# A change to a kernel

A Trainium2 kernel in Tile for eight cores. Each change is traced through the code before it is run; then its result is given, and at the end why.

## The inputs

From the reference program:

~~~python
kernel_name = 'mk_xattn_ffn_d1_seqx_r4_9a0e3e'
~~~

The reference program's inputs, by name, type and shape, before any split over the cores:

~~~text
x: bfloat16 [1, 2048, 256]
ctx_512: bfloat16 [1, 1601, 128]
L0_xattn_Wq: bfloat16 [256, 256]
L0_xattn_Wkv: bfloat16 [512, 128]
L0_xattn_Wo: bfloat16 [256, 256]
L0_ffn_kernel_router_DE: bfloat16 [256, 8]
L0_ffn_kernel_gating_EDF: bfloat16 [8, 256, 512]
L0_ffn_kernel_up_EDF: bfloat16 [8, 256, 512]
L0_ffn_kernel_down_EFD: bfloat16 [8, 512, 256]
~~~

## The kernel

This version passes the check below.

~~~python
import contextlib
import numpy as np
import concourse.bass as bass
from concourse import mybir
from concourse.masks import make_identity
from concourse.kernels.custom_comms.mesh import tile_mesh_allgather_device
F32 = mybir.dt.float32
BF = mybir.dt.bfloat16
ACT = mybir.ActivationFunctionType
ALU = mybir.AluOpType
T = 256
QB = 64
NB = T // QB
S = 1601
NJ = 12
E = 8
FF = 512
def input_shard_spec():
    return {"x": (None, ("core_a", "core_b", "hbm"), None)}
def _consts():
    c = np.zeros((128, 436), np.float32)
    p = np.arange(128)
    c[:, 0] = (p // 16) % 2 == 0
    c[:, 1] = (p // 16) % 2 == 1
    for h in range(8):
        c[:, 2 + h] = p // 16 == h
        c[:, 18 + 8 + h] = p // 16 == h
    for h in range(16):
        c[h, 34 + h % 2] = 1.0
        a = 164 + (h // 2) * 34 + (h % 2) * 17
        c[h, a:a + 17] = 1.0
    c[:, 36:164] = np.eye(128)
    return c
def kernel(tc, ins, outs):
    nc = tc.nc
    x_d = ins["x"][0]
    z_d = ins["ctx_512"][0]
    wq_d, wkv_d, wo_d = ins["L0_xattn_Wq"], ins["L0_xattn_Wkv"], ins["L0_xattn_Wo"]
    wr_d = ins["L0_ffn_kernel_router_DE"]
    wg_d, wu_d, wd_d = (ins["L0_ffn_kernel_gating_EDF"], ins["L0_ffn_kernel_up_EDF"],
                        ins["L0_ffn_kernel_down_EFD"])
    out_d = outs[0][0]
    const_d = nc.inline_tensor(_consts(), name="kconsts")
    with contextlib.ExitStack() as st:
        cp = st.enter_context(tc.sbuf_pool(name="cp", bufs=1))
        wk = st.enter_context(tc.sbuf_pool(name="wk", bufs=2))
        ptp = st.enter_context(tc.sbuf_pool(name="ptp", bufs=12))
        ps_s = st.enter_context(tc.psum_pool(name="ps_s", bufs=2))
        ps_o = st.enter_context(tc.psum_pool(name="ps_o", bufs=1))
        ps_g = st.enter_context(tc.psum_pool(name="ps_g", bufs=2))
        ps_m = st.enter_context(tc.psum_pool(name="ps_m", bufs=1))
        ET = mybir.EngineType
        st.enter_context(tc.manual_schedule(engines={ET.PE, ET.Activation, ET.DVE}))
        cst = cp.tile([128, 436], F32, name="cst")
        x_sb = cp.tile([128, 2, 256], BF, name="x_sb")
        z_sb = cp.tile([128, 13, 128], BF, name="z_sb")
        z64 = cp.tile([128, 128], BF, name="z64")
        wkv_sb = cp.tile([128, 4, 128], BF, name="wkv_sb")
        wq_sb = cp.tile([128, 2, 256], BF, name="wq_sb")
        wo_sb = cp.tile([128, 2, 256], BF, name="wo_sb")
        xr = x_d.rearrange("(t p) d -> p t d", p=128)
        wkvr = wkv_d.rearrange("(o p) l -> p o l", p=128)
        nc.sync.dma_start(out=x_sb[:, 0], in_=xr[:, 0])
        nc.scalar.dma_start(out=wkv_sb[:, 0], in_=wkvr[:, 0])
        nc.sync.dma_start(out=z_sb[:, 0:4, :], in_=z_d[0:512, :].rearrange("(p j) l -> p j l", p=128))
        nc.scalar.dma_start(out=wq_sb[:], in_=wq_d.rearrange("(o p) i -> p o i", p=128))
        nc.sync.dma_start(out=cst[:, 0:36], in_=const_d[:, 0:36])
        nc.sync.dma_start(out=z_sb[:, 4:12, :], in_=z_d[512:1536, :].rearrange("(p j) l -> p j l", p=128))
        nc.sync.dma_start(out=wkv_sb[:, 1:4], in_=wkvr[:, 1:4])
        nc.sync.dma_start(out=x_sb[:, 1], in_=xr[:, 1])
        nc.sync.dma_start(out=z64[0:64, :], in_=z_d[1536:1600, :])
        nc.sync.dma_start(out=z64[64:128, :], in_=z_d[1536:1600, :])
        nc.sync.dma_start(out=z_sb[0:1, 12, :], in_=z_d[1600:1601, :])
        nc.sync.dma_start(out=cst[:, 36:436], in_=const_d[:, 36:436])
        nc.sync.dma_start(out=wo_sb[:], in_=wo_d.rearrange("(o p) i -> p o i", p=128))
        x_res = cp.tile([64, NB, 256], BF, name="x_res")
        nc.sync.dma_start(out=x_res[:], in_=x_d.rearrange("(b p) d -> p b d", p=64))
        wr_b = cp.tile([128, 2, 8], BF, name="wr_b")
        nc.sync.dma_start(out=wr_b[:], in_=wr_d.rearrange("(k p) e -> p k e", p=128))
        wg = cp.tile([128, E, 2, FF], BF, name="wg")
        wu = cp.tile([128, E, 2, FF], BF, name="wu")
        wd = cp.tile([128, E, 4, 256], BF, name="wd")
        for e in range(E):
            nc.sync.dma_start(out=wg[:, e], in_=wg_d[e].rearrange("(k p) f -> p k f", p=128))
            nc.sync.dma_start(out=wu[:, e], in_=wu_d[e].rearrange("(k p) f -> p k f", p=128))
            nc.sync.dma_start(out=wd[:, e], in_=wd_d[e].rearrange("(f p) d -> p f d", p=128))
        zz = cp.tile([128, 512], BF, name="zz")
        nc.vector.memset(zz[:], 0.0)
        def warm(n, w=512):
            dum = ps_g.tile([128, 512], F32, name="dum", tag="g")
            for _ in range(n):
                nc.tensor.matmul(dum[:, 0:w], zz[:, 0:128], zz[:, 0:w])
        warm(5)
        tb = cp.tile([1, 1], F32, name="tb")
        nc.scalar.activation(tb[:], zz[0:1, 0:1], ACT.Exp)
        identb = cp.tile([128, 128], BF, name="identb")
        make_identity(nc, identb[:])
        ident = cst[:, 36:164]
        nhalf = cp.tile([128, 2], F32, name="nhalf")
        nc.gpsimd.memset(nhalf[:], -0.5)
        onesb = cp.tile([64, 128], BF, name="onesb")
        nc.gpsimd.memset(onesb[:], 1.0)
        V = cp.tile([128, NJ, 16, 17], BF, name="V")
        VL = cp.tile([128, 4, 2, 34], BF, name="VL")
        v1r = cp.tile([1, 16, 17], BF, name="v1r")
        def rstd_of(mv, n, w, out):
            ve = wk.tile([128, 2], F32, name="ve")
            nc.vector.tensor_scalar(ve[0:n, 0:w], mv, 1e-5, None, ALU.add)
            nc.gpsimd.tensor_tensor(out, ve[0:n, 0:w], nhalf[0:n, 0:w], ALU.pow)
        vcopy = nc.vector.tensor_copy
        acopy = nc.scalar.copy
        xn = cp.tile([128, 2, 256], BF, name="xn")
        ln = []
        for t in range(2):
            st1 = cp.tile([128, 6], F32, name=f"st1{t}")
            mv1 = cp.tile([128, 2], F32, name=f"mv1{t}")
            rs1 = cp.tile([128, 1], F32, name=f"rs1{t}")
            ln.append((st1, mv1, rs1))
        def ln_a(t):
            st1, mv1, rs1 = ln[t]
            nc.vector.bn_stats(st1[:], x_sb[:, t, :])
            nc.vector.bn_aggr(mv1[:], st1[:])
            rstd_of(mv1[:, 1:2], 128, 1, rs1[:])
        def ln_b(t):
            st1, mv1, rs1 = ln[t]
            nc.vector.tensor_scalar(xn[:, t, :], x_sb[:, t, :], mv1[:, 0:1], rs1[:], ALU.subtract, ALU.mult)
        wkvT = cp.tile([128, 512], BF, name="wkvT")
        wqT = cp.tile([128, 2, 256], BF, name="wqT")
        zT = cp.tile([128, 13 * 128], BF, name="zT")
        zT1 = cp.tile([128, 1], BF, name="zT1")
        KT = [cp.tile([128, 13 * 128], BF, name=f"KT{u}") for u in range(2)]
        K1 = [cp.tile([128, 1], F32, name=f"K1{u}") for u in range(2)]
        xnT = cp.tile([128, 2, 256], BF, name="xnT")
        Qp = [cp.tile([128, 2, T], BF, name=f"Qp{u}") for u in range(2)]
        Qz = [cp.tile([128, 4, 2, T], BF, name=f"Qz{u}") for u in range(2)]
        for u in range(2):
            nc.gpsimd.memset(Qz[u][:], 0.0)
        def ztrans(c, eng):
            pz = ps_g.tile([128, 512], BF, name="pz", tag="g")
            for i in range(4):
                nc.tensor.transpose(pz[:, i * 128:(i + 1) * 128], z_sb[:, 4 * c + i, :], identb[:])
            eng(zT[:, c * 512:(c + 1) * 512], pz[:])
        def kproj(u, c, eng):
            pk = ps_g.tile([128, 512], F32, name="pk", tag="g")
            nc.tensor.matmul(pk[:], wkvT[:, u * 128:(u + 1) * 128], zT[:, c * 512:(c + 1) * 512])
            eng(KT[u][:, c * 512:(c + 1) * 512], pk[:])
        def vproj(j0, eng):
            pv = ps_g.tile([128, 2, 256], F32, name="pv", tag="g")
            for i in range(2):
                nc.tensor.matmul(pv[:, i, :], zT[:, (j0 + i) * 128:(j0 + i + 1) * 128], wkvT[:, 256:512])
            eng(V[:, j0:j0 + 2, :, 0:16], pv[:].rearrange("p i (h d) -> p i h d", d=16))
        def xtrans(t):
            px = ps_g.tile([128, 2, 128], BF, name="px", tag="g")
            for k in range(2):
                nc.tensor.transpose(px[:, k, :], xn[:, t, k * 128:(k + 1) * 128], identb[:])
            vcopy(xnT[:, :, t * 128:(t + 1) * 128], px[:])
        def qproj(u, t, split):
            ts = slice(t * 128, (t + 1) * 128)
            pqq = ps_g.tile([128, 128], F32, name="pqq", tag="g")
            for k in range(2):
                nc.tensor.matmul(pqq[:], wqT[:, k, u * 128:(u + 1) * 128], xnT[:, k, ts],
                                 start=(k == 0), stop=(k == 1))
            nc.vector.tensor_scalar(Qp[u][:, 0, ts], pqq[:], cst[:, 0:1], None, ALU.mult)
            if split:
                nc.scalar.mul(Qp[u][:, 1, ts], pqq[:], cst[:, 1:2])
            else:
                nc.vector.tensor_scalar(Qp[u][:, 1, ts], pqq[:], cst[:, 1:2], None, ALU.mult)
            for g in range(4):
                rs = slice(32 * g, 32 * g + 32)
                nc.gpsimd.tensor_copy(Qz[u][rs, g, :, ts], Qp[u][rs, :, ts])
        ln_a(0)
        pw = ps_g.tile([128, 128], BF, name="pw", tag="g")
        nc.tensor.transpose(pw[:], wkv_sb[:, 0, :], identb[:])
        acopy(wkvT[:, 0:128], pw[:])
        warm(1)
        pz = ps_g.tile([128, 512], BF, name="pz0", tag="g")
        for i in range(4):
            nc.tensor.transpose(pz[:, i * 128:(i + 1) * 128], z_sb[:, i, :], identb[:])
        acopy(zT[:, 0:256], pz[:, 0:256])
        ln_b(0)
        vcopy(zT[:, 256:512], pz[:, 256:512])
        pq = ps_g.tile([128, 2, 256], BF, name="pq", tag="g")
        for k in range(2):
            for o in range(2):
                nc.tensor.transpose(pq[:, k, o * 128:(o + 1) * 128], wq_sb[:, o, k * 128:(k + 1) * 128], identb[:])
        vcopy(wqT[:], pq[:])
        xtrans(0)
        pk = ps_g.tile([128, 512], F32, name="pk0", tag="g")
        for i in range(2):
            nc.tensor.matmul(pk[:, 256 * i:256 * i + 256], wkvT[:, 0:128], zT[:, 256 * i:256 * i + 256])
        acopy(KT[0][:, 0:512], pk[:])
        qproj(0, 0, False)
        nc.gpsimd.memset(V[:, :, :, 16:17], 1.0)
        nc.gpsimd.memset(VL[:], 0.0)
        nc.gpsimd.memset(VL[0:64, :, 0, :].rearrange("p g (a c) -> p g a c", a=2)[:, :, :, 16:17], 1.0)
        nc.gpsimd.memset(VL[64:128, :, 1, :].rearrange("p g (a c) -> p g a c", a=2)[:, :, :, 16:17], 1.0)
        nc.gpsimd.memset(v1r[:], 1.0)
        wr = cp.tile([128, 2, 8], F32, name="wr")
        nc.gpsimd.tensor_copy(wr[:], wr_b[:])
        woT = cp.tile([128, 2, 256], BF, name="woT")
        wops = []
        for o in range(2):
            for par in range(2):
                wop = cp.tile([128, 8, 16], BF, name=f"wop{o}{par}")
                nc.gpsimd.tensor_copy(wop[:], wo_sb[:, o, :].rearrange("p (r a d) -> p r a d", a=2, d=16)[:, :, par, :])
                wops.append(wop)
        V1 = cp.tile([16, 272], BF, name="V1")
        P1 = cp.tile([16, NB, 2, QB], BF, name="P1")
        kbs = [cp.tile([128, 16], BF, name=f"kb{u}") for u in range(2)]
        def wkv_rest():
            pw = ps_g.tile([128, 384], BF, name="pwr", tag="g")
            for o in range(3):
                nc.tensor.transpose(pw[:, o * 128:(o + 1) * 128], wkv_sb[:, o + 1, :], identb[:])
            vcopy(wkvT[:, 128:512], pw[:])
        def left_t():
            pz = ps_g.tile([128, 256], BF, name="pz3", tag="g")
            nc.tensor.transpose(pz[:, 0:128], z64[:], identb[:])
            nc.tensor.transpose(pz[:, 128:129], z_sb[0:1, 12, :], identb[0:1, 0:1])
            vcopy(zT[:, 1536:1664], pz[:, 0:128])
            vcopy(zT1[:], pz[:, 128:129])
        def left_k():
            for u in range(2):
                pk = ps_g.tile([128, 65], F32, name="pk3", tag="g")
                nc.tensor.matmul(pk[:, 0:64], wkvT[:, u * 128:(u + 1) * 128], zT[:, 1536:1600])
                nc.tensor.matmul(pk[:, 64:65], wkvT[:, u * 128:(u + 1) * 128], zT1[:])
                vcopy(KT[u][:, 1536:1600], pk[:, 0:64])
                vcopy(K1[u][:], pk[:, 64:65])
                nc.vector.tensor_scalar(kbs[u][:], cst[:, 2 + 16 * u:18 + 16 * u], K1[u][:], None, ALU.mult)
        def left_v():
            pv = ps_g.tile([128, 256], F32, name="pv3", tag="g")
            nc.tensor.matmul(pv[:], zT[:, 1536:1664], wkvT[:, 256:512])
            for u in range(2):
                sl = slice(64 * u, 64 * u + 64)
                for a in range(2):
                    vcopy(VL[sl, :, u, 17 * a:17 * a + 16],
                          pv[sl, 128 * u:128 * u + 128].rearrange("p (g a d) -> p g a d", a=2, d=16)[:, :, a, :])
        def left_v1():
            pv1 = ps_g.tile([1, 256], F32, name="pv1", tag="g")
            nc.tensor.matmul(pv1[:], zT1[:], wkvT[:, 256:512])
            vcopy(v1r[:, :, 0:16], pv1[:].rearrange("p (h d) -> p h d", d=16))
        def left_v1b():
            pv1b = ps_g.tile([16, 272], F32, name="pv1b", tag="g")
            nc.tensor.matmul(pv1b[:], onesb[0:1, 0:16], v1r[:].rearrange("p h d -> p (h d)"))
            nc.vector.tensor_tensor(V1[:], pv1b[:], cst[0:16, 164:436], ALU.mult)
        def wo_t(o):
            pw2 = ps_g.tile([128, 2, 128], BF, name="pw2", tag="g")
            for par in range(2):
                nc.tensor.transpose(pw2[:, par, :], wops[2 * o + par][:].rearrange("p r d -> p (r d)"), identb[:])
            vcopy(woT[:, :, o * 128:(o + 1) * 128], pw2[:])
        p1 = cp.tile([16, T], F32, name="p1")
        def key1_s():
            ps1 = ps_g.tile([16, 256], F32, name="ps1", tag="g")
            n = 0
            for u in range(2):
                for par in range(2):
                    nc.tensor.matmul(ps1[:], kbs[u][:], Qp[u][:, par, :], start=(n == 0), stop=(n == 3))
                    n += 1
            nc.scalar.activation(p1[:], ps1[:], ACT.Exp, scale=0.25)
            for par in range(2):
                nc.vector.tensor_scalar(P1[:, :, par, :], p1[:].rearrange("p (b q) -> p b q", b=NB),
                                        cst[0:16, 34 + par:35 + par], None, ALU.mult)
        def prologue_rest():
            for f in (lambda: ztrans(1, vcopy), wkv_rest, lambda: kproj(0, 1, vcopy), lambda: ztrans(2, vcopy),
                      lambda: kproj(0, 2, vcopy), lambda: vproj(0, vcopy), lambda: vproj(2, vcopy),
                      lambda: qproj(1, 0, False), lambda: kproj(1, 0, vcopy), lambda: vproj(4, vcopy),
                      lambda: vproj(6, vcopy), lambda: kproj(1, 1, vcopy), lambda: vproj(8, vcopy),
                      lambda: vproj(10, vcopy), left_t, lambda: kproj(1, 2, vcopy), lambda: ln_a(1),
                      left_k, lambda: ln_b(1), left_v, left_v1, lambda: xtrans(1), left_v1b,
                      lambda: qproj(0, 1, False), lambda: qproj(1, 1, False), lambda: wo_t(0), lambda: wo_t(1),
                      key1_s):
                f()
                yield
        def chain(b, o_ps, ctx):
            r = wk.tile([128, 8], F32, name="r")
            on = wk.tile([128, 8, 16], F32, name="on")
            for a in range(2):
                sl = slice(64 * a, 64 * a + 64)
                nc.vector.reciprocal(r[sl, :], o_ps[sl, :, 17 * a + 16])
                nc.vector.tensor_tensor(on[sl, :, :], o_ps[sl, :, 17 * a:17 * a + 16],
                                        r[sl, :].unsqueeze(2).to_broadcast([64, 8, 16]), ALU.mult)
            yield
            pt = ps_m.tile([128, 128], F32, name="pt", tag="m")
            nc.tensor.transpose(pt[:], on[:].rearrange("p r d -> p (r d)"), ident)
            oT = wk.tile([128, 2, 128], BF, name="oT")
            vcopy(oT[:, 0, :], pt[:])
            nc.vector.tensor_tensor(oT[:, 1, :], pt[:], oT[:, 0, :], ALU.subtract)
            yield
            pw3 = ps_m.tile([64, 256], F32, name="pw3", tag="m")
            n = 0
            for hl in range(2):
                for a in range(2):
                    nc.tensor.matmul(pw3[:], oT[:, hl, 64 * a:64 * a + 64], woT[:, a, :], start=(n == 0), stop=(n == 3))
                    n += 1
            x1 = wk.tile([64, 256], F32, name="x1", bufs=4)
            nc.vector.tensor_tensor(x1[:], pw3[:], x_res[:, b, :], ALU.add)
            st2 = wk.tile([64, 6], F32, name="st2")
            mv2 = wk.tile([64, 2], F32, name="mv2")
            rs2 = wk.tile([64, 1], F32, name="rs2")
            nc.vector.bn_stats(st2[:], x1[:])
            nc.vector.bn_aggr(mv2[:], st2[:])
            rstd_of(mv2[:, 1:2], 64, 1, rs2[:])
            yield
            xn2 = wk.tile([64, 256], F32, name="xn2")
            nc.vector.tensor_scalar(xn2[:], x1[:], mv2[:, 0:1], rs2[:], ALU.subtract, ALU.mult)
            yield
            px2 = ps_m.tile([128, 2, 64], F32, name="px2", tag="m")
            for k in range(2):
                nc.tensor.transpose(px2[:, k, :], xn2[:, k * 128:(k + 1) * 128], cst[0:64, 36:100])
            xT = wk.tile([128, 2, 64], F32, name="xT")
            xTb = wk.tile([128, 2, 64], BF, name="xTb", bufs=4)
            vcopy(xT[:], px2[:])
            vcopy(xTb[:], px2[:])
            yield
            pr = ps_m.tile([64, 8], F32, name="pr", tag="m")
            for k in range(2):
                nc.tensor.matmul(pr[:], xT[:, k, :], wr[:, k, :], start=(k == 0), stop=(k == 1))
            lg = wk.tile([64, 8], F32, name="lg")
            vcopy(lg[:], pr[:])
            m8 = wk.tile([64, 8], F32, name="m8")
            nc.vector.max(m8[:], lg[:])
            nm = wk.tile([64, 1], F32, name="nm")
            nc.vector.tensor_scalar(nm[:], m8[:, 0:1], -1.0, None, ALU.mult)
            yield
            pe = wk.tile([64, 8], F32, name="pe")
            sm = wk.tile([64, 1], F32, name="sm")
            nc.scalar.activation(pe[:], lg[:], ACT.Exp, bias=nm[:], accum_out=sm[:])
            yield
            rr = wk.tile([64, 1], F32, name="rr")
            nc.vector.reciprocal(rr[:], sm[:])
            yield
            ep = wk.tile([64, 8], F32, name="ep")
            nc.scalar.activation(ep[:], pe[:], ACT.Exp, scale=rr[:])
            yield
            me = wk.tile([64, 8], F32, name="me")
            s2 = wk.tile([64, 1], F32, name="s2")
            nc.vector.scalar_tensor_tensor(me[:], lg[:], m8[:, 1:2], ep[:], ALU.is_ge, ALU.mult, accum_out=s2[:])
            r2 = wk.tile([64, 1], F32, name="r2")
            nc.vector.reciprocal(r2[:], s2[:])
            w = wk.tile([64, 8], BF, name="w")
            nc.vector.tensor_scalar(w[:], me[:], r2[:], 0.5, ALU.mult, ALU.mult)
            wdg = wk.tile([64, 8, 64], BF, name="wdg")
            nc.vector.tensor_tensor(wdg[:], identb[0:64, 0:64].unsqueeze(1).to_broadcast([64, 8, 64]),
                                    w[:].unsqueeze(2).to_broadcast([64, 8, 64]), ALU.mult)
            yield
            pwb = ps_m.tile([128, 8, 64], F32, name="pwb", tag="m")
            nc.tensor.matmul(pwb[:].rearrange("p e t -> p (e t)"), onesb[:], wdg[:].rearrange("p e t -> p (e t)"))
            xw = wk.tile([128, 2, 8, 64], BF, name="xw", bufs=4)
            for k in range(2):
                nc.vector.tensor_tensor(xw[:, k], pwb[:], xTb[:, k, :].unsqueeze(1).to_broadcast([128, 8, 64]), ALU.mult)
            ctx.update(x1=x1, xTb=xTb, xw=xw)
            yield
        every = cp.tile([64, NB, 8, 256], BF, name="every")
        class Experts:
            def __init__(self, b, ctx):
                self.b, self.x1, self.xTb, self.xw = b, ctx["x1"], ctx["xTb"], ctx["xw"]
                self.pd = None
                self.next = 0
                self.q_tanh, self.q_prod, self.q_down = [], [], []
            def gate_up(self, half, pool=None):
                if half == 0:
                    if pool is None:
                        self.pg = ps_g.tile([128, 2, 4, 64], F32, name="pg", tag="g")
                    else:
                        self.pg = pool.tile([128, 2, 4, 2, 64], F32, name="pg", tag="s")[:, 0].rearrange(
                            "p (a f) c q -> p a (f c) q", a=2)
                e, pg = self.next, self.pg
                for f in range(4):
                    for k in range(2):
                        if half == 0:
                            nc.tensor.matmul(pg[:, 0, f, :], wg[:, e, k, f * 128:(f + 1) * 128], self.xTb[:, k, :],
                                             start=(k == 0), stop=(k == 1))
                        else:
                            nc.tensor.matmul(pg[:, 1, f, :], wu[:, e, k, f * 128:(f + 1) * 128], self.xw[:, k, e, :],
                                             start=(k == 0), stop=(k == 1))
                if half == 1:
                    self.next += 1
                    self.q_tanh.append((e, pg))
            def tanh(self, it):
                e, pg = it
                th = wk.tile([128, 4, 64], F32, name="th", bufs=3)
                nc.scalar.activation(th[:], pg[:, 0], ACT.Tanh, scale=0.5)
                self.q_prod.append((e, pg, th))
            def prod(self, it):
                e, pg, th = it
                a = wk.tile([128, 4, 64], F32, name="a")
                nc.vector.scalar_tensor_tensor(a[:], th[:], 1.0, pg[:, 0], ALU.add, ALU.mult)
                h = wk.tile([128, 4, 64], BF, name="h", bufs=4)
                nc.vector.tensor_tensor(h[:], a[:], pg[:, 1], ALU.mult)
                self.q_down.append((e, h))
            def down(self, it):
                e, h = it
                if self.pd is None:
                    self.fresh = self.b + 2 not in d_tiles
                    if self.fresh:
                        od = ps_o.tile([128, 400], F32, name="od", tag="o")
                        self.pd = od[:, 272:400].rearrange("p (r c) -> p r c", c=64)
                    else:
                        self.pd = d_tiles[self.b + 2]
                for dd in range(2):
                    for f in range(4):
                        nc.tensor.matmul(self.pd[:, dd, :], wd[:, e, f, dd * 128:(dd + 1) * 128], h[:, f, :],
                                         start=(self.fresh and e == 0 and f == 0 and dd == 0),
                                         stop=(e == E - 1 and f == 3), skip_group_check=True)
                if e == E - 1:
                    fins.append(self.finish())
                    next(fins[-1])
            def idle(self):
                return self.next == E and not (self.q_tanh or self.q_prod or self.q_down)
            def finish(self):
                b = self.b
                ds = wk.tile([128, 2, 64], F32, name="ds")
                vcopy(ds[:], self.pd)
                yield
                pf = ps_m.tile([64, 256], F32, name="pf", tag="m")
                for dd in range(2):
                    nc.tensor.transpose(pf[:, dd * 128:(dd + 1) * 128], ds[:, dd, :], ident)
                Y = wk.tile([64, 256], BF, name="Y")
                nc.vector.tensor_tensor(Y[:], pf[:], self.x1[:], ALU.add)
                tile_mesh_allgather_device(tc, every[:, b], Y[:], "R p f -> S p R f",
                                           replica_groups=[list(range(8))])
                nc.sync.dma_start(out=out_d.rearrange("(r b p) d -> b p r d", r=8, p=64)[b], in_=every[:, b])
                yield
        slots = [(b, s) for b in range(NB) for s in range(25)]
        banks = [(k, g) for k in range(25) for g in range(4)]
        tiles = [banks[i:i + 2] for i in range(0, 100, 2)]
        o_tiles = {}
        d_tiles = {}
        left = {b: 100 for b in range(NB)}
        started = set()
        def scores(tl, full=False):
            ps = ps_s.tile([128, 2, 4, 2, 64], F32, name="ps", tag="s")
            for i in range(4):
                for bi, (k, g) in enumerate(tl):
                    b, s = slots[4 * k + i]
                    rows = slice(32 * g, 32 * g + 32)
                    if full and s < 24:
                        u, j = divmod(s, 12)
                        nc.tensor.matmul(ps[:, bi, i], KT[u][:, j * 128:(j + 1) * 128],
                                         Qz[u][:, g, :, b * QB:(b + 1) * QB])
                    elif full:
                        for u in range(2):
                            nc.tensor.matmul(ps[64 * u:64 * u + 64, bi, i], KT[u][:, 1536:1600],
                                             Qz[u][:, g, :, b * QB:(b + 1) * QB], tile_position=(0, 64 * u))
                    elif s < 24:
                        u, j = divmod(s, 12)
                        nc.tensor.matmul(ps[:, bi, i], KT[u][rows, j * 128:(j + 1) * 128],
                                         Qp[u][rows, :, b * QB:(b + 1) * QB], tile_position=(32 * g, 0))
                    else:
                        for u in range(2):
                            nc.tensor.matmul(ps[64 * u:64 * u + 64, bi, i], KT[u][rows, 1536:1600],
                                             Qp[u][rows, :, b * QB:(b + 1) * QB], tile_position=(32 * g, 64 * u))
            return ps
        def expo(ps):
            pt = ptp.tile([128, 2, 4, 128], BF, name="ptile")
            nc.scalar.activation(pt[:].rearrange("p a b c -> p (a b c)"), ps[:].rearrange("p a b c d -> p (a b c d)"),
                                 ACT.Exp, scale=0.25)
            return pt
        pend = []
        cur_b = [0]
        def av(b, s, g, pslot):
            if b not in o_tiles:
                od = ps_o.tile([128, 400], F32, name="od", tag="o")
                o_tiles[b] = od[:, 0:272].rearrange("p (r c) -> p r c", c=34)
                d_tiles[b] = od[:, 272:400].rearrange("p (r c) -> p r c", c=64)
            o = o_tiles[b]
            first = b not in started
            started.add(b)
            if s < 24:
                u, j = divmod(s, 12)
                pr = 4 * u + g
                nc.tensor.matmul(o[:, pr, :], pslot,
                                 V[:, j, 2 * pr:2 * pr + 2, :].rearrange("p a c -> p (a c)"),
                                 start=first, stop=False, skip_group_check=True)
            else:
                nc.tensor.matmul(o.rearrange("p (u g) c -> p u g c", u=2)[:, :, g, :], pslot,
                                 VL[:, g, :, :], start=False, stop=False, skip_group_check=True)
            left[b] -= 1
            if left[b] == 0:
                nc.tensor.matmul(o.rearrange("p r c -> p (r c)"),
                                 P1[:, b].rearrange("p a q -> p (a q)"),
                                 V1[:], start=False, stop=True, skip_group_check=True)
        def av_push(tl, pt):
            for bi, (k, g) in enumerate(tl):
                for i in range(4):
                    b, s = slots[4 * k + i]
                    pend.append((b, s, g, pt[:, bi, i, :]))
        def av_run():
            b = cur_b[0]
            rest = []
            for it in pend:
                if it[0] == b:
                    av(*it)
                else:
                    rest.append(it)
            pend[:] = rest
            if left[b] == 0:
                block_done(b)
                cur_b[0] = min(b + 1, NB - 1)
        jobs = prologue_rest()
        chains, ffns, fins = [], [], []
        def step(q):
            while q:
                try:
                    next(q[0])
                    return
                except StopIteration:
                    q.pop(0)
        def block_done(b):
            ctx = {}
            def go():
                yield from chain(b, o_tiles[b], ctx)
                ffns.append(Experts(b, ctx))
            c = go()
            next(c)
            chains.append(c)
        def chain_step():
            if chains:
                try:
                    next(chains[0])
                except StopIteration:
                    chains.pop(0)
        n_t = len(tiles)
        pts = []
        credit = 0.0
        na = 0
        for ti in range(n_t + 2):
            x = ffns[0] if ffns and ffns[0].b + 2 in d_tiles else None
            busy = x is not None and x.next < E
            if ti < n_t:
                ps = scores(tiles[ti], full=(ti >= 2 and not busy))
            next(jobs, None)
            n_prod = n_down = 0
            if x is not None:
                n_prod, n_down = len(x.q_prod), len(x.q_down)
                while x.q_tanh:
                    x.tanh(x.q_tanh.pop(0))
            if ti < n_t:
                pts.append((tiles[ti], expo(ps)))
            chain_step()
            step(fins)
            new = False
            if x is not None:
                for _ in range(n_prod):
                    x.prod(x.q_prod.pop(0))
                for _ in range(n_down):
                    x.down(x.q_down.pop(0))
                credit += 0.9
                if x.next < E and credit >= 1.0:
                    new = True
                    credit -= 1.0
                    x.gate_up(0)
            lag = 5 if ti < 12 else max(2, 5 - (ti - 10) // 2)
            while na <= ti - lag:
                av_push(*pts[na])
                na += 1
            cb = cur_b[0]
            if cb < 3 or cb in d_tiles or not any(f.b == cb - 3 for f in ffns):
                av_run()
            if ti == n_t + 1:
                av_run()
            next(jobs, None)
            if new:
                x.gate_up(1)
            if x is not None and x.idle():
                ffns.pop(0)
                credit = 0.0
        while chains or ffns or fins:
            x = ffns[0] if ffns else None
            chain_step()
            step(fins)
            if x is not None:
                n_prod, n_down = len(x.q_prod), len(x.q_down)
                while x.q_tanh:
                    x.tanh(x.q_tanh.pop(0))
                for _ in range(n_prod):
                    x.prod(x.q_prod.pop(0))
                if x.next < E:
                    pool = ps_s if x.next % 2 else None
                    x.gate_up(0, pool)
                    chain_step()
                    x.gate_up(1, pool)
                for _ in range(n_down):
                    x.down(x.q_down.pop(0))
                if x.idle():
                    ffns.pop(0)
~~~

## The check

Each version is built for the chip and then run in the instruction-level simulator with its race detector on. The run must end, and the outputs must be finite and agree with the reference within bounds. A version can fail by a data race, a semaphore race, a deadlock, NaN or inf, wrong values, a read of memory that it has not written, or a refusal by the build. The simulator fills memory that was never written with NaN and refuses most reads of bytes that still belong to an earlier tile. Tile gives a tile its slot at its first write; tiles of one tag take their slots in the order in which the code first writes them, while other ready work may be reordered; a deadlock over slots is found when the kernel is built.

## Change 1, to the kernel above

~~~diff
--- before.py
+++ after.py
@@ -100,6 +100,8 @@
         nc.gpsimd.memset(nhalf[:], -0.5)
         onesb = cp.tile([64, 128], BF, name="onesb")
         nc.gpsimd.memset(onesb[:], 1.0)
+        ebase = cp.tile([64, 8], F32, name="ebase")
+        nc.gpsimd.memset(ebase[:], float(np.e))
         V = cp.tile([128, NJ, 16, 17], BF, name="V")
         VL = cp.tile([128, 4, 2, 34], BF, name="VL")
         v1r = cp.tile([1, 16, 17], BF, name="v1r")
@@ -133,8 +135,7 @@
         xnT = cp.tile([128, 2, 256], BF, name="xnT")
         Qp = [cp.tile([128, 2, T], BF, name=f"Qp{u}") for u in range(2)]
         Qz = [cp.tile([128, 4, 2, T], BF, name=f"Qz{u}") for u in range(2)]
-        for u in range(2):
-            nc.gpsimd.memset(Qz[u][:], 0.0)
+        nc.vector.memset(Qz[0][:], 0.0)
         def ztrans(c, eng):
             pz = ps_g.tile([128, 512], BF, name="pz", tag="g")
             for i in range(4):
@@ -190,6 +191,7 @@
             nc.tensor.matmul(pk[:, 256 * i:256 * i + 256], wkvT[:, 0:128], zT[:, 256 * i:256 * i + 256])
         acopy(KT[0][:, 0:512], pk[:])
         qproj(0, 0, False)
+        nc.gpsimd.memset(Qz[1][:], 0.0)
         nc.gpsimd.memset(V[:, :, :, 16:17], 1.0)
         nc.gpsimd.memset(VL[:], 0.0)
         nc.gpsimd.memset(VL[0:64, :, 0, :].rearrange("p g (a c) -> p g a c", a=2)[:, :, :, 16:17], 1.0)
@@ -303,6 +305,7 @@
             xn2 = wk.tile([64, 256], F32, name="xn2")
             nc.vector.tensor_scalar(xn2[:], x1[:], mv2[:, 0:1], rs2[:], ALU.subtract, ALU.mult)
             yield
+            yield
             px2 = ps_m.tile([128, 2, 64], F32, name="px2", tag="m")
             for k in range(2):
                 nc.tensor.transpose(px2[:, k, :], xn2[:, k * 128:(k + 1) * 128], cst[0:64, 36:100])
@@ -318,35 +321,47 @@
             vcopy(lg[:], pr[:])
             m8 = wk.tile([64, 8], F32, name="m8")
             nc.vector.max(m8[:], lg[:])
-            nm = wk.tile([64, 1], F32, name="nm")
-            nc.vector.tensor_scalar(nm[:], m8[:, 0:1], -1.0, None, ALU.mult)
-            yield
+            dl = wk.tile([64, 8], F32, name="dl")
+            nc.vector.tensor_scalar(dl[:], lg[:], m8[:, 0:1], None, ALU.subtract)
             pe = wk.tile([64, 8], F32, name="pe")
+            nc.gpsimd.tensor_tensor(pe[:], ebase[:], dl[:], ALU.pow)
+            yield
+            yield
             sm = wk.tile([64, 1], F32, name="sm")
-            nc.scalar.activation(pe[:], lg[:], ACT.Exp, bias=nm[:], accum_out=sm[:])
-            yield
+            nc.vector.tensor_reduce(sm[:], pe[:], mybir.AxisListType.X, ALU.add)
+            p8 = wk.tile([64, 8], F32, name="p8")
+            nc.vector.max(p8[:], pe[:])
             rr = wk.tile([64, 1], F32, name="rr")
             nc.vector.reciprocal(rr[:], sm[:])
-            yield
-            ep = wk.tile([64, 8], F32, name="ep")
-            nc.scalar.activation(ep[:], pe[:], ACT.Exp, scale=rr[:])
-            yield
-            me = wk.tile([64, 8], F32, name="me")
-            s2 = wk.tile([64, 1], F32, name="s2")
-            nc.vector.scalar_tensor_tensor(me[:], lg[:], m8[:, 1:2], ep[:], ALU.is_ge, ALU.mult, accum_out=s2[:])
-            r2 = wk.tile([64, 1], F32, name="r2")
-            nc.vector.reciprocal(r2[:], s2[:])
+            dp = wk.tile([64, 1], F32, name="dp")
+            nc.vector.scalar_tensor_tensor(dp[:], p8[:, 1:2], p8[:, 0:1], rr[:], ALU.subtract, ALU.mult)
+            t2 = wk.tile([64, 1], F32, name="t2")
+            nc.gpsimd.tensor_tensor(t2[:], ebase[:, 0:1], dp[:], ALU.pow)
+            yield
+            wv = wk.tile([64, 4], F32, name="wv")
+            nc.vector.tensor_scalar(wv[:, 0:1], t2[:], 1.0, 2.0, ALU.add, ALU.mult)
+            nc.vector.reciprocal(wv[:, 1:2], wv[:, 0:1])
+            nc.vector.tensor_tensor(wv[:, 2:3], wv[:, 1:2], t2[:], ALU.mult)
+            nc.vector.tensor_tensor(wv[:, 3:4], wv[:, 1:2], wv[:, 2:3], ALU.subtract)
+            yield
+            wa = wk.tile([64, 8], F32, name="wa")
+            nc.vector.tensor_scalar(wa[:], lg[:], m8[:, 0:1], wv[:, 3:4], ALU.is_ge, ALU.mult)
+            wb = wk.tile([64, 8], F32, name="wb")
+            nc.vector.tensor_scalar(wb[:], lg[:], m8[:, 1:2], wv[:, 2:3], ALU.is_ge, ALU.mult)
             w = wk.tile([64, 8], BF, name="w")
-            nc.vector.tensor_scalar(w[:], me[:], r2[:], 0.5, ALU.mult, ALU.mult)
+            nc.vector.tensor_tensor(w[:], wa[:], wb[:], ALU.add)
             wdg = wk.tile([64, 8, 64], BF, name="wdg")
-            nc.vector.tensor_tensor(wdg[:], identb[0:64, 0:64].unsqueeze(1).to_broadcast([64, 8, 64]),
+            nc.gpsimd.tensor_tensor(wdg[:], identb[0:64, 0:64].unsqueeze(1).to_broadcast([64, 8, 64]),
                                     w[:].unsqueeze(2).to_broadcast([64, 8, 64]), ALU.mult)
+            yield
             yield
             pwb = ps_m.tile([128, 8, 64], F32, name="pwb", tag="m")
             nc.tensor.matmul(pwb[:].rearrange("p e t -> p (e t)"), onesb[:], wdg[:].rearrange("p e t -> p (e t)"))
             xw = wk.tile([128, 2, 8, 64], BF, name="xw", bufs=4)
             for k in range(2):
                 nc.vector.tensor_tensor(xw[:, k], pwb[:], xTb[:, k, :].unsqueeze(1).to_broadcast([128, 8, 64]), ALU.mult)
+                if k == 0:
+                    yield
             ctx.update(x1=x1, xTb=xTb, xw=xw)
             yield
         every = cp.tile([64, NB, 8, 256], BF, name="every")
@@ -527,7 +542,7 @@
             x = ffns[0] if ffns and ffns[0].b + 2 in d_tiles else None
             busy = x is not None and x.next < E
             if ti < n_t:
-                ps = scores(tiles[ti], full=(ti >= 2 and not busy))
+                ps = scores(tiles[ti], full=(ti >= 2))
             next(jobs, None)
             n_prod = n_down = 0
             if x is not None:
@@ -536,12 +551,13 @@
                     x.tanh(x.q_tanh.pop(0))
             if ti < n_t:
                 pts.append((tiles[ti], expo(ps)))
-            chain_step()
-            step(fins)
             new = False
             if x is not None:
                 for _ in range(n_prod):
                     x.prod(x.q_prod.pop(0))
+            chain_step()
+            step(fins)
+            if x is not None:
                 for _ in range(n_down):
                     x.down(x.q_down.pop(0))
                 credit += 0.9
@@ -566,20 +582,25 @@
                 credit = 0.0
         while chains or ffns or fins:
             x = ffns[0] if ffns else None
+            if x is None:
+                chain_step()
+                step(fins)
+                continue
+            n_prod, n_down = len(x.q_prod), len(x.q_down)
+            while x.q_tanh:
+                x.tanh(x.q_tanh.pop(0))
+            for _ in range(n_prod):
+                x.prod(x.q_prod.pop(0))
+            new = x.next < E
+            pool = ps_s if x.next % 2 else None
+            if new:
+                x.gate_up(0, pool)
             chain_step()
             step(fins)
-            if x is not None:
-                n_prod, n_down = len(x.q_prod), len(x.q_down)
-                while x.q_tanh:
-                    x.tanh(x.q_tanh.pop(0))
-                for _ in range(n_prod):
-                    x.prod(x.q_prod.pop(0))
-                if x.next < E:
-                    pool = ps_s if x.next % 2 else None
-                    x.gate_up(0, pool)
-                    chain_step()
-                    x.gate_up(1, pool)
-                for _ in range(n_down):
-                    x.down(x.q_down.pop(0))
-                if x.idle():
-                    ffns.pop(0)
+            if new:
+                x.gate_up(1, pool)
+            for _ in range(n_down):
+                x.down(x.q_down.pop(0))
+            chain_step()
+            if x.idle():
+                ffns.pop(0)
~~~

### Trace

1. Hunks in order.
- `ebase`: new [64,8] F32 constant in `cp`, filled by gpsimd.
- `Qz[0]` zeroed on vector; `Qz[1]` zeroed on gpsimd after `qproj(0, 0, False)`.
- `chain`: an extra `yield` after `xn2`; the router uses gpsimd `pow`; new `wk` tiles `dl`, `p8`, `dp`, `t2`, `wv`, `wa`, `wb`; `wdg` moves to gpsimd; further yields are added, one of them between the two `xw` products that read `pwb` (`ps_m`, tag "m", bufs=1).
- Main loop: `full=(ti >= 2)`; the prods move ahead of `chain_step(); step(fins)`.
- Tail loop: rewritten, with two `chain_step()` calls around `gate_up(1)` and the downs.

2. `Qz`. The writers after the memset are the gpsimd copies in `qproj`. `Qz[0]` is zeroed before `qproj(0,0)`. `Qz[1]` is zeroed before `qproj(1,0)`, which runs inside `prologue_rest`. The accesses are traced, so memset, copy and matmul are ordered by Tile. The first full score with u=1 comes at s=12, k=3, tile 6. `prologue_rest` advances two jobs per trip, so `qproj(1,0)`, its eighth job, is emitted at ti=3. Closed.

3. Full scores while experts are busy: the rows of `Qz` outside group g are zero, so a K=128 product equals the 32-row one. Block b's columns for t=1 come from `qproj(0,1)` and `qproj(1,1)`, jobs 24 and 25, emitted by ti=12. Block 2 starts at slot 50, tile 24. Closed.

4. Router values. `dl` = lg−max, and `pe` = e^dl. `dp` = (p8[1]−p8[0])·rr is the difference of the top two probabilities, and t2 = e^dp. Then wv0 = 2(1+t2), wv1 = 1/wv0, wv2 = wv1·t2, wv3 = wv1−wv2. The top entry gets wv3+wv2 = 1/(2(1+t2)) and the second gets wv2. The removed code gave 0.5·ep/s2, the same ratio. Every gpsimd operand (`ebase`, `dl`, `dp`, `identb`, `w`) is in SBUF, so the Trainium skill's PSUM rule for GpSimd (PSUM page) is kept. Each column of `wv` is written before it is read. Values hold.

5. The yield inside `pwb`:
`nc.vector.tensor_tensor(xw[:, k], pwb[:], ...)` / `if k == 0:` / `yield`.
Question: can another tag "m" tile be written between k=0 and k=1? Only `chains[0]` is advanced, and the first segment run by `block_done` uses no PSUM of that tag. That leaves `finish`, whose second segment writes `pf` (tag "m") and reads it with `Y` on vector. If `step(fins)` reaches that segment while a chain is paused there, `pf` needs the one slot that `pwb` holds until xw k=1. Vector is under `manual_schedule`, so `Y` would stand ahead of xw k=1. The trips must be counted.

6. Chain segments after the one in `block_done`: 1 pt, 2 pw3, 3 xn2, 4 empty, 5 px2, 6 pr/pow, 7 empty, 8 sm..t2, 9 wv, 10 wa..wdg, 11 empty, 12 pwb and xw0, 13 xw1, 14 end with `ffns.append`.

7. Main loop. Block 0 ends with tile 13. At ti=16 the lag is 2, so pushes reach tile 14 and `block_done(0)` runs. c0 takes segments 1..14 at ti=17..30. Block 1 ends at tile 25, ti=27; c1 takes 1..14 at ti=31..44. Block 2 ends at tile 37, ti=39; c2 takes segment 1 at ti=45 and segment 7 at ti=51.
Expert 0 is seen from ti=31, with credit 0.9 there and a gate at 32..39. Tanh, prod and down follow at +1, +2, +3, so the down of e=7 is at ti=42 and emits `ds`. c1's segment 12 is also at 42, while `fins` is empty at `step(fins)`. At 43 segment 13 precedes `pf`. Safe by one trip.

8. Block 3. At ti=40..42 the test `f.b == cb - 3` holds it back; it starts at 43 and sets `d_tiles[3]`. Tiles 36..43 are then live, 8 of 12 `ptile` slots. Expert 1 is seen from ti=45, with gates at 46..51 for e=0..5. At ti=51 tile 49 is pushed, the first `av_run` brings `left[3]` to 0 and `block_done(3)` runs. Then `if ti == n_t + 1: av_run()` finds `pend` empty and `left[3] == 0`, and runs `block_done(3)` again. So chains = [c2, c3, c3'], a repeat that the before version also makes.

9. Tail trips, two chain segments each, `step(fins)` between them.
- Trip 1: c2 8, 9. Trip 2: 10, 11. Trip 3: 12, 13, `fins` empty. Trip 4: 14 (Expert 2 appended), then c3 1.
- Expert 1: gates e6, e7 in trips 1, 2; last down in trip 5; its `pf` is in trip 6, between c3's 4 and 5. No clash.
- c3: 2,3 in trip 5; 4,5 in 6; 6,7 in 7; 8,9 in 8; 10,11 in 9; 12,13 in 10 with `fins` empty; 14 in trip 11, then c3' 1.
- Expert 2: gates in trips 6..13, downs in 9..16. Trip 16's down of e=7 appends `finish` and emits `ds`.
- c3': 2,3 in trip 12; 4,5 in 13; 6,7 in 14; 8,9 in 15; 10,11 in 16; **12 first in trip 17**.

10. Trip 17: the first `chain_step()` writes `pwb` and emits xw k=0. `step(fins)` then emits Expert 2's `pf` transposes and `nc.vector.tensor_tensor(Y[:], pf[:], ...)`. Only the second `chain_step()` emits xw k=1. The `pf` transpose waits for the "m" slot; the slot waits for `pwb`'s last reader, xw k=1; xw k=1 follows `Y` on vector; `Y` waits for `pf`. This is a closed cycle with `ps_m` at bufs=1.

11. Remaining: the tail's use of `ps_s` for `pg` alternates as before, and the prods precede `gate_up` in each trip. `wk` tiles with bufs=2 are consumed within a few segments; c3 and c3' hold two `on` tiles, which fit. Nothing else was found.

12. Weighing: the arithmetic and operands hold, and the main loop misses the clash by one trip, but the repeated block 3 chain meets it in tail trip 17. The order is fixed by Python emission and `manual_schedule`, so it does not depend on timing. The forecast is a slot deadlock, to be found when the kernel is built.

Verdict before the run: it deadlocks (chance of passing: 7 in 100).

### Result

The version deadlocked.

~~~text
concourse.bass_interp.DeadlockException: Deadlock detected!
Tile pf_2543 (needed by I-2544, InstMatmult from kernel.py::431) is waiting for a slot of tag 'm' of pool 'ps_m' (bufs=1); all of that tag's slots are held by pwb_2539.
If the tiles on a line above must be live at the same time, raise bufs= for their tag or give some of them another tag.
Core 0, ins I-2545, InstMatmult from kernel.py::431 deadlocked waiting for instruction I-2544, InstMatmult from kernel.py::431 to start in instruction I-2545
Core 0, ins I-2547, InstTensorTensor from kernel.py::433 deadlocked waiting for instruction I-2545, InstMatmult from kernel.py::431 to complete in instruction I-2547
Core 0, ins I-2547, InstTensorTensor from kernel.py::433 deadlocked waiting for instruction I-2544, InstMatmult from kernel.py::431 to complete in instruction I-2547
Core 0, ins I-2552, InstRemoteDMABroadcastHostgenTriggerAnt from custom_comms/mesh.py::144 deadlocked waiting for instruction I-2547, InstTensorTensor from kernel.py::433 to complete in instruction I-2552
Core 0, ins I-2553, InstRemoteWaitInc from custom_comms/mesh.py::156 deadlocked waiting for instruction I-2552, InstRemoteDMABroadcastHostgenTriggerAnt from custom_comms/mesh.py::144 to complete in instruction I-2553
Core 0, ins I-2554, InstDMACopy from kernel.py::436 deadlocked waiting for instruction I-2553, InstRemoteWaitInc from custom_comms/mesh.py::156 to complete in instruction I-2554
Core 0, ins I-2555, InstMatmult from kernel.py::388 deadlocked waiting for instruction I-2545, InstMatmult from kernel.py::431 to start in instruction I-2555
Core 0, ins I-2556, InstMatmult from kernel.py::388 deadlocked waiting for instruction I-2555, InstMatmult from kernel.py::388 to start in instruction I-2556
Core 0, ins I-2557, InstMatmult from kernel.py::388 deadlocked waiting for instruction I-2556, InstMatmult from kernel.py::388 to start in instruction I-2557
Core 0, ins I-2558, InstMatmult from kernel.py
~~~

## Trying a fix

Step 10 found this fault. The holder `pwb_2539` and waiter `pf_2543` are its two tag 'm' tiles; I-2544 and I-2545 are the `pf` transposes, and I-2547 is the `Y` add. Deleting the `yield` between both `xw` reads protects every trip, including the main loop's near miss in step 7.

~~~diff
--- before.py
+++ after.py
@@ -361,6 +361,4 @@
             for k in range(2):
                 nc.vector.tensor_tensor(xw[:, k], pwb[:], xTb[:, k, :].unsqueeze(1).to_broadcast([128, 8, 64]), ALU.mult)
-                if k == 0:
-                    yield
             ctx.update(x1=x1, xTb=xTb, xw=xw)
             yield
~~~

Both `xw` products now precede any `pf`, so `ps_m` is free without `Y`. Each chain loses one segment: Expert 0 gates at ti=31..38, block 3 starts at 42 with seven `ptile` slots live, and Expert 1 gates at 44..51. Its `ds` precedes Expert 2's fresh `od`. No other `yield` splits a tag 'm' tile from its readers. The remaining risk is a race or value fault that the deadlock hid. Chance of passing: 90 in 100.

The patched version passed the check.

The pass confirms that the slot deadlock is gone and that no race or wrong value stood behind it; the patched version was not run on a chip. It bears out no single count of the forecast. The patch cures the fault and gives up only the pause between the two `xw` products. The second `block_done(3)` at `ti == n_t + 1` stays; a guard there would drop c3' but leave the one-trip margin of step 7.

## Why change 1 failed

The rule that decides the case is that a slot stays held until its tile's last reader, so where a tag has one slot that reader must not stand, on a queue kept in written order, behind an instruction that waits for the tag's next tile. Here `Y` is that instruction. It comes from `bufs=1`, `manual_schedule` and the message. In the passing kernel both `xw` products stood in one segment, so `step(fins)` could not fall between them.

On a chip. The build stops while the instructions are being ordered, so no program exists and nothing reaches a chip.

The trace in hindsight. Steps 5 and 8 to 10 decided it and hold: the open `pwb` across a yield, the repeated block 3 chain, and the segment count in the tail. The message settles the question of step 5 but prints no trip. Its I-2555, kernel.py::388, is by line count the `wu` half of `gate_up`, which agrees with Expert 3's first `gate_up(1)` after `step(fins)` in trip 17. The pass of the patched version agrees with steps 4 and 11 as well.

To carry over. When a yield is put between two reads of a tile whose tag has one slot, list every other generator that writes that tag and count, through the tail loop and any repeated block, whether its step can put an instruction that waits for the new tile between those reads on a queue kept in written order.
